# A change to a kernel

A Trainium2 kernel in raw Bass. Each change is traced through the code before it is run; then its result is given, and at the end why.

## The inputs

From the reference program:

~~~python
kernel_name = 'mk_gnn_preln_d2_gnn_r8_5f0a21'
~~~

The reference program's inputs, by name, type and shape:

~~~text
x: float32 [1250, 512]
src: int32 [20000]
dst: int32 [20000]
edge_type_2: int32 [20000]
node_vec1: float32 [1250, 1]
L0_gnn_f_w1: float32 [64, 16]
L0_gnn_f_b1: float32 [16]
L0_gnn_f_w2: float32 [16, 16]
L0_gnn_f_b2: float32 [16]
L0_gnn_s1_w: float32 [4, 16, 512]
L0_gnn_s1_b: float32 [4, 512]
L0_gnn_b1_w: float32 [4, 16, 512]
L0_gnn_b1_b: float32 [4, 512]
L0_gnn_wq: float32 [4, 512, 512]
L0_gnn_bq: float32 [4, 512]
L0_gnn_wk: float32 [4, 512, 512]
L0_gnn_bk: float32 [4, 512]
L0_gnn_wv: float32 [4, 512, 512]
L0_gnn_bv: float32 [4, 512]
L0_gnn_wo: float32 [4, 512, 512]
L0_gnn_bo: float32 [4, 512]
L0_gnn_s2_w: float32 [4, 16, 512]
L0_gnn_s2_b: float32 [4, 512]
L0_gnn_b2_w: float32 [4, 16, 512]
L0_gnn_b2_b: float32 [4, 512]
L0_gnn_m_w1: float32 [4, 512, 512]
L0_gnn_m_b1: float32 [4, 512]
L0_gnn_m_w2: float32 [4, 512, 512]
L0_gnn_m_b2: float32 [4, 512]
L1_gnn_basis1: float32 [30, 512, 512]
L1_gnn_att1: float32 [2, 30]
L1_gnn_gate_w1: float32 [2, 512, 1]
L1_gnn_root1: float32 [512, 512]
L1_gnn_bias1: float32 [512]
L1_gnn_basis2: float32 [30, 512, 512]
L1_gnn_att2: float32 [2, 30]
L1_gnn_gate_w2: float32 [2, 512, 1]
L1_gnn_root2: float32 [512, 512]
L1_gnn_bias2: float32 [512]
~~~

## The kernel

This version passes the check below. Parts that the changes do not touch are left out, as marked.

~~~python
import math
import concourse.bass as bass
from concourse import mybir
from contextlib import ExitStack
def gnn_kernel(nc, x_in, src, dst, edge_type, noise,
               f_w1, f_b1, f_w2, f_b2, s1_w, s1_b, b1_w, b1_b, wq, bq, wk, bk, wv, bv, wo, bo,
               s2_w, s2_b, b2_w, b2_b, m_w1, m_b1, m_w2, m_b2,
               basis1, att1, gate_w1, root1, bias1, basis2, att2, gate_w2, root2, bias2, out,
               edge_table, x_lat, score_bias, adj, rel_w, h_rgcn):
    fp32, f32r, bf16, f16 = mybir.dt.float32, mybir.dt.float32r, mybir.dt.bfloat16, mybir.dt.float16
    i32, i16 = mybir.dt.int32, mybir.dt.int16
    ALU, ACT, AX = mybir.AluOpType, mybir.ActivationFunctionType, mybir.AxisListType
    N, D = x_in.shape
    E = src.shape[0]
    T = 125
    NT = N // T
    W = 2 * T
    NP = N // W
# ... lines 19 to 34 left out
    R, B = att1.shape
# ... lines 36 to 38 left out
    with ctx:
# ... lines 40 to 62 left out
        large_flag = sb("large_flag", [1, 1], i32)
        BASE = (nc.sbuf_base + 63) // 64 * 64
        END = nc.sbuf_usable_end
        class Map:
            def __init__(self, at):
                self.at = at
            def __call__(self, name, shape, dt=fp32):
                size = 2 if dt in (bf16, f16, i16) else 4
                for n in shape[1:]:
                    size *= n
                t = nc.alloc_sbuf_tensor_at(name, shape, dt, offset=self.at)
                self.at += (size + 31) // 32 * 32
                assert self.at <= END, (name, self.at, END)
                return t
        m = Map(BASE)
        k_hi = m("k_hi", [128, H, SW], f32r)
        k_lo = m("k_lo", [128, H, SW], f32r)
        v_hi = m("v_hi", [T, NT, D], f32r)
        v_lo = m("v_lo", [T, NT, D], f32r)
        q_raw = m("q_raw", [128, H, N])
        SCRATCH0 = m.at
        cond3 = m("cond3", [96, N], f32r)
        SCRATCH = m.at
        TOP = END // 64 * 64 - 5 * 4 * D * 2
        m = Map(TOP)
        w_raw = m("w_raw", [128, 4, D])
# ... lines 89 to 106 stand in the diff
        pT_hi = [m(f"pT_hi{i}", [T, NT, W], f32r) for i in range(2)]
        pT_lo = [m(f"pT_lo{i}", [T, NT, W], f32r) for i in range(2)]
        prob = [m(f"prob{i}", [T, SW]) for i in range(3)]
        sbias = [[m(f"sbias{i}{a}", [T, SW]) for a in range(2)] for i in range(2)]
        assert m.at <= TOP
        m = Map(BASE)
        wo_hi, wo_lo = m("wo_hi", [128, 4, D], f32r), m("wo_lo", [128, 4, D], f32r)
        w1_hi, w1_lo = m("w1_hi", [128, 4, D], f32r), m("w1_lo", [128, 4, D], f32r)
        w2_hi, w2_lo = m("w2_hi", [128, 4, D], f32r), m("w2_lo", [128, 4, D], f32r)
        bo3, b23 = m("bo3", [128, D], f32r), m("b23", [128, D], f32r)
        row_raw = m("row_raw", [1, 2, D])
        assert m.at <= SCRATCH0 - 20000
# ... lines 119 to 132 stand in the diff
        self_term = m("self_term", [T, NT, D])
        wr_hi = [m(f"wr_hi{i}", [128, 4, D], f32r) for i in range(3)]
        wr_lo = [m(f"wr_lo{i}", [128, 4, D], f32r) for i in range(3)]
        RG = m.at
        w_rawr = m("w_rawr", [128, 4, D])
        rb3 = m("rb3", [128, D], f32r)
        rb_raw = m("rb_raw", [1, D])
        gw_hl = m("gw_hl", [128, 4, 2 * R], f32r)
        xr = m("xr", [T, 2, D])
        lr = m("lr", [T, 2, D])
        yr = m("yr", [T, 2, D])
        rT_hi = m("rT_hi", [128, 4, W], f32r)
        rT_lo = m("rT_lo", [128, 4, W], f32r)
        m = Map(RG)
        adj16 = [m(f"adj16{i}", [T, NB, T], i16) for i in range(2)]
        adj_hi = [m(f"adj_hi{i}", [T, NB, T], f32r) for i in range(2)]
        adj_lo = [m(f"adj_lo{i}", [T, NB, T], f32r) for i in range(2)]
        res = [m(f"res{i}", [T, D]) for i in range(2)]
        xres = m("xres", [T, D])
        m = Map(BASE)
        src_i, dst_i, typ_i = m("src_i", [128, EC], i32), m("dst_i", [128, EC], i32), m("typ_i", [128, EC], i32)
        dst_f, typ_f, tile_f = m("dst_f", [128, EC]), m("typ_f", [128, EC]), m("tile_f", [128, EC])
        bucket = m("bucket", [128, EC])
        bucket_id = m("bucket_id", [128, NB])
        mask = m("mask", [128, NB, EC], bf16)
        lower = m("lower", [128, 128], bf16)
# ... lines 159 to 171 left out
        ph = m("ph", [F2, N])
        ph_int = m("ph_int", [F2, N])
        freq_off = m("freq_off", [F2, 2])
        freq_i = m("freq_i", [F2, 1])
        fw1 = m("fw1", [F2, C])
        fw2 = m("fw2", [C, C])
        fb = m("fb", [C, 4])
        z1 = m("z1", [C, N])
        z2 = m("z2", [C, N])
        assert m.at <= SCRATCH0
        m = Map(SCRATCH)
        group_tile = m("group_tile", [1, NG], i32)
        table = m("table", [128, TC, 2])
        basis_t = [m(f"basis_t{i}", [4 * B, QL, D]) for i in range(3)]
        att_z = [m(f"att_z{l}", [4 * B, 15 + 128]) for l in range(2)]
        w_out = [m(f"w_out{i}", [128, D]) for i in range(2)]
        x0 = [m(f"x0{i}", [T, 2, D]) for i in range(NP)]
        m = Map(BASE)
        count = m("count", [T, NB, SW], i16)
        count_add = [m(f"count_add{i}", [T, SW], i16) for i in range(2)]
        node_no = m("node_no", [128, SW], f16)
        src_hot = [m(f"src_hot{i}", [128, 2, SW], bf16) for i in range(2)]
        dst_hot = [m(f"dst_hot{i}", [128, 2, 128], bf16) for i in range(2)]
        assert m.at <= SCRATCH0
        m = Map(SCRATCH)
        csum = [m(f"csum{i}", [T, NT, T]) for i in range(2)]
# ... lines 198 to 203 stand in the diff
                self.sem = ctx.enter_context(nc.semaphore(name))
                self.setup, self.layer, self.unit = setup, layer, unit
        def value(s, where, i):
            if isinstance(where, str):
                return ({"setup": 0, "final": s.setup + LAYERS * s.layer}[where] + i + 1) * s.unit
            return where * (s.layer * s.unit) + (s.setup + i + 1) * s.unit
        def wait(eng, s, where, i):
            eng.wait_ge(s.sem, value(s, where, i))
        pe_end = Signal("pe_end", 3, 3)
        act_end = Signal("act_end", 3, 3)
        dve_end = Signal("dve_end", 3, 3)
        pool_end = Signal("pool_end", 3, 3)
        ENDS = (pe_end, act_end, dve_end, pool_end)
# ... lines 217 to 227 stand in the diff
        mod_ps = Signal("mod_ps", 0, 20)
        y_ready = Signal("y_ready", 0, 20)
        yT_ps = Signal("yT_ps", 0, 20)
        yT_hi_done = Signal("yT_hi_done", 0, 20)
        yT_lo_done = Signal("yT_lo_done", 0, 20)
        w_in = Signal("w_in", 2, 6, 16)
        w_hi_done = Signal("w_hi_done", 1, 6)
        w_lo_done = Signal("w_lo_done", 1, 6)
        cols_ready = Signal("cols_ready", 0, 1)
        rows_in = Signal("rows_in", 0, 3, 16)
        rows_ready_l = Signal("rows_ready_l", 0, 2)
        k_ps = Signal("k_ps", 0, 20)
        q_ps = Signal("q_ps", 0, 20)
        v_ps = Signal("v_ps", 0, 10)
        k_hi_done = Signal("k_hi_done", 0, 20)
        k_lo_done = Signal("k_lo_done", 0, 20)
        q_done = Signal("q_done", 0, 20)
        v_hi_done = Signal("v_hi_done", 0, 10)
        v_lo_done = Signal("v_lo_done", 0, 10)
        sbias_in = [Signal(f"sbias_in{i}{a}", 0, 3 - i, 16) for i in range(2) for a in range(2)]
        q_hi_done = Signal("q_hi_done", 0, 20)
        q_lo_done = Signal("q_lo_done", 0, 20)
        s_ps = Signal("s_ps", 0, 40)
        masked = Signal("masked", 0, 40)
        negmax_ready = Signal("negmax_ready", 0, 40)
        exp_done = Signal("exp_done", 0, 40)
# ... lines 254 to 269 left out
        x_done = Signal("x_done", 0, 10)
        x_stored = [Signal(f"x_stored{i}", (3, 2)[i], (3, 2)[i], 16) for i in range(2)]
        def plain(name):
            return ctx.enter_context(nc.semaphore(name))
        (consts, edges_in, noise_in, fw_in, att_in, sp_passed, bias_cols_ps, table_filled, table_in, h0_ready) = map(plain, (
             "consts", "edges_in", "noise_in", "fw_in", "att_in", "sp_passed", "bias_cols_ps", "table_filled", "table_in", "h0_ready"))
# ... lines 276 to 287 left out
        adj_stored = [plain(f"adj_stored{i}") for i in range(2)]
# ... lines 289 to 306 left out
        for p in range(NP):
# ... lines 308 to 310 left out
            MLP_GROUPS += [(x_done, 2 * p), (x_done, 2 * p + 1)]
# ... lines 312 to 322 left out
        def pair_rows(a, p):
            return a[W * p:W * (p + 1), :].rearrange("(a t) d -> t a d", t=T)
        @block.sync
        def _(sp):
# ... lines 327 to 331 left out
            def load_w(where, index, w, n):
                if n or not isinstance(where, str):
                    wait(sp, w_lo_done, where, n - (1 if isinstance(where, str) else 2))
                    sp.sem_inc(sp_passed, 1)
# ... lines 336 to 350 left out
                             a.rearrange("l (c p) -> (l c) p", p=128)).then_inc(fw_in, 16)
            for l, a in enumerate((gate_w1, gate_w2)):
                r0 = 4 * LAYERS * H - 2 * R * 4 + R * 4 * l
                sp.dma_start(rows_all[r0:r0 + R * 4, :],
                             a.rearrange("r (c p) a -> (r c) (p a)", p=128)).then_inc(fw_in, 16)
            sp.wait_ge(att_zeroed, 2)
            for l, att in enumerate((att1, att2)):
                for r in range(R):
                    for ii in range(4):
                        col = 15 + 64 * r + 16 * ii
                        sp.dma_start(att_z[l][ii * B:(ii + 1) * B, col:col + 1],
                                     att[r, :].rearrange("(b a) -> b a", a=1)).then_inc(att_in, 16)
            sp.wait_ge(empty_ready, 1)
            sp.dma_start(edge_table.rearrange("(p c) k -> p (c k)", c=TC), empty[:]).then_inc(table_filled, 16)
            for n in range(NL):
                l, q0 = divmod(n * QL, Q)
                if n >= 3:
                    sp.wait_ge(basis_used, n - 2)
                rows = (basis1, basis2)[l].rearrange("b (i q) d -> i b q d", q=Q)
                for ii in range(4):
                    sp.dma_start(basis_t[n % 3][ii * B:(ii + 1) * B, :, :], rows[ii, :, q0:q0 + QL, :])\
                        .then_inc(basis_in[n % 3], 16)
            load_mods("setup", 0, ((s1_w, s1_b), (b1_w, b1_b)))
            load_w("setup", 0, wk, 0)
            sp.wait_ge(scattered, 16 * EC)
            sp.dma_start(table[:].rearrange("p c k -> p (c k)"),
# ... lines 377 to 382 stand in the diff
            load_w("setup", 0, wq, 1)
# ... lines 384 to 402 stand in the diff
                        if p >= 2:
                            wait(sp, masked, lay, 8 * (p - 2) + 6 + a)
# ... lines 405 to 411 stand in the diff
                        load_w(lay, lay, wo, 3)
# ... lines 413 to 419 stand in the diff
                wait(sp, mod_ready, lay, 0)
                sp.sem_inc(sp_passed, 1)
                load_mods(lay, following, ((s1_w, s1_b), (b1_w, b1_b)))
# ... lines 423 to 432 stand in the diff
            wait(sp, x_stored[1], "final", -1)
            for l, (root, bias) in enumerate(((root1, bias1), (root2, bias2))):
                if l:
                    for s in r_end:
                        sp.wait_ge(s, 2)
                    for i in range(2):
                        sp.wait_ge(r_out_stored[i], 16 * NT // 2)
                sp.dma_start(rb_raw[:], bias.rearrange("(a n) -> a n", a=1)).then_inc(r_small_in, 16)
                for n, w in enumerate((rel_w[l, 0, :, :], rel_w[l, 1, :, :], root)):
                    if n:
                        sp.wait_ge(r_w_lo, 3 * l + n)
                    sp.dma_start(w_rawr[:], w.rearrange("(c p) d -> p c d", p=128)).then_inc(r_w_in, 16)
                for p in range(NP):
                    if l == 0:
                        if p:
                            sp.wait_ge(r_x1_stored, 16 * p)
                        sp.dma_start(xr[:], pair_rows(x_in, p)).then_inc(r_x_in, 16)
                        sp.dma_start(lr[:], pair_rows(x_lat, p)).then_inc(r_x_in, 16)
                        sp.wait_ge(r_x1_ready, p + 1)
                        if p:
                            sp.wait_ge(r_h_ready, p)
                        sp.dma_start(pair_rows(x_lat, p), xr[:]).then_inc(r_x1_stored, 16)
                        sp.wait_ge(r_h_ready, p + 1)
                    else:
                        if p:
                            sp.wait_ge(r_hT_ps, 2 * (NP + p))
                        sp.dma_start(yr[:], pair_rows(h_rgcn, p)).then_inc(r_h_in, 16)
                for s in r_end:
                    sp.wait_ge(s, 2 * l + 1)
                for i in range(2):
                    sp.wait_ge(adj_stored[i], 16 * NT // 2)
                sp.wait_ge(r_x1_stored, 16 * NP)
                for t in range(NT):
# ... lines 466 to 469 left out
                    if l:
                        if t >= 1:
                            sp.wait_ge(r_res_ready, n)
                        sp.dma_start(xres[:], x_lat[T * t:T * (t + 1), :]).then_inc(r_xres_in, 16)
# ... lines 474 to 481 left out
        def _(pool):
# ... lines 483 to 492 left out
            pool.memset(ones_b[:], 1.0).then_inc(consts, 1)
            pool.memset(ident[:], 0.0).then_inc(consts, 1)
            pool.wait_ge(consts, 4)
            pool.affine_select(out=lower[:], in_=lower[:], compare_op=ALU.is_gt, fill=0.0, base=0,
                               pattern=[[1, 128]], channel_multiplier=-1).then_inc(consts, 1)
            pool.affine_select(out=ident[:], in_=ident[:], compare_op=ALU.not_equal, fill=1.0, base=0,
                               pattern=[[-1, 128]], channel_multiplier=1).then_inc(consts, 1)
            pool.iota(bucket_id[:], [[1, NB]], base=0, channel_multiplier=0,
                      allow_small_or_imprecise_dtypes=True).then_inc(consts, 1)
            pool.iota(group_no[:], [[1, NG]], base=0, channel_multiplier=0,
                      allow_small_or_imprecise_dtypes=True).then_inc(consts, 1)
            def inv_std(where, i):
                s = i % 2
                wait(pool, var_ready, where, i)
                pool.tensor_tensor(rstd[0:T, s, :], var_eps[0:T, s, :], neg_half[0:T, :], ALU.pow)\
                    .then_inc(rstd_ready.sem, 1)
            pool.wait_ge(rows_ready, 1)
            pool.wait_ge(table_filled, 16)
            for c in range(EC):
                pool.indirect_dma_start(edge_table, bass.IndirectOffsetOnAxis(ap=row_i[:, c:c + 1], axis=0),
                                        payload[:, c, :], None).then_inc(scattered, 16)
                if c % 12 == 11 and c // 12 < NP:
                    inv_std("setup", c // 12)
            pool.drain().then_inc(pool_end.sem, 1)
            phase_begins(pool, "setup", 0)
            pool.iota(node_no[:], [[1, SW]], base=0, channel_multiplier=0,
# ... lines 519 to 529 stand in the diff
                    wait(pool, inv_ready, lay, u)
                    pool.tensor_tensor(pool_slot[0:1, 1 + u % 8:2 + u % 8], pool_slot[0:1, 0:1], pool_slot[0:1, 0:1], ALU.mult)
                    pool.tensor_scalar(prob[u % 3][:, 0:SPLIT], prob[u % 3][:, 0:SPLIT], inv_den[0:T, u % 4:u % 4 + 1], None, ALU.mult)\
# ... lines 533 to 540 stand in the diff
                inv_std("final", p)
        @block.tensor
        def _(pe):
            pe.wait_ge(consts, 6)
            pe.wait_ge(mask_ready, 1)
            mask_f = mask[:].rearrange("p k c -> p (k c)")
            for c in range(NRC):
                if c >= 2:
                    pe.wait_ge(rank_out, c - 1)
                    pe.wait_ge(tot_out, c - 1)
                cols = mask_f[:, c * RC:(c + 1) * RC]
                pe.matmul(PS[:, c % 2, 0:RC], lower[:], cols, start=True, stop=True)
                pe.matmul(PS[:, 2 + c % 2, 0:RC], ones_b[:], cols, start=True, stop=True).then_inc(rank_ps, 1)
            pe.wait_ge(fw_in, 16 * 9)
            pe.transpose(PS[:, 7, 0:4 * LAYERS * H], rows_all[:], ident[0:4 * LAYERS * H, 0:4 * LAYERS * H])\
                .then_inc(bias_cols_ps, 1)
            pe.wait_ge(sin_done, 1)
            for j, (c0, cn) in enumerate(CH):
                z = pe.matmul(PS[0:C, 4 + j, 0:cn], fw1[:], ph[:, c0:c0 + cn], start=True, stop=True)
            z.then_inc(z1_ps, 1)
            pe.wait_ge(att_in, 16 * 2 * R * 4)
            pe.wait_ge(rank_out, NRC)
            for n in range(NW):
                if n == 4:
                    pe.wait_ge(silu_done, 1)
                    for j, (c0, cn) in enumerate(CH):
# ... lines 567 to 647 left out
            with pe.Fori(0, LAYERS) as lay:
# ... lines 649 to 651 left out
                for a in range(2):
                    transposed(lay, 0, 0, a, yt[0])
                for p in range(NP):
# ... lines 655 to 674 left out
                    if p + 1 < NP:
                        transposed(lay, 0, p + 1, 0, yt[(p + 1) % 2])
# ... lines 677 to 683 left out
                    if p + 1 < NP:
                        transposed(lay, 0, p + 1, 1, yt[(p + 1) % 2])
# ... lines 686 to 742 left out
                for a in range(2):
                    transposed(lay, 1, 0, a, ym[0])
                for p in range(NP):
# ... lines 746 to 758 left out
                    for a in range(2):
                        bank_free(pe, MLP_GROUPS, x_done, 2 * p + a, lay)
                        rows(bank_of(MLP_GROUPS, x_done, 2 * p + a), a, hT_hi, hT_lo, w2_hi, w2_lo, b23,
# ... lines 762 to 765 left out
                    if p + 1 < NP:
                        for a in range(2):
                            transposed(lay, 1, p + 1, a, ym[(p + 1) % 2])
# ... lines 769 to 833 left out
        def _(act):
# ... lines 835 to 837 left out
            for p in range(NP):
                act.dma_start(x0[p][:], pair_rows(x_in, p)).then_inc(x_loaded[p % 2].sem, 16)
# ... lines 840 to 849 left out
            for n in range(NW):
                l, q0 = divmod(16 * n, Q)
                if n == 8:
                    for p in range(NP):
                        act.wait_ge(h0_ready, p + 1)
                        act.dma_start(pair_rows(x_lat, p), x0[p][:]).then_inc(x_stored[p % 2].sem, 16)
# ... lines 856 to 861 left out
                    act.dma_start(rel_w[l, r, :, :].rearrange("(i q) d -> i q d", q=Q)[:, q0:q0 + 16, :],
                                  w_out[n % 2][64 * r:64 * (r + 1), :]).then_inc(w_stored[n % 2], 16)
            act.drain().then_inc(act_end.sem, 1)
            phase_begins(act, "setup", 0)
            def group_to_int(it, b, first):
                act.wait_ge(count_ps, 2 * it + (b + 1))
                if not first:
                    act.wait_ge(count_added, 2 * it + b)
                act.activation(count_add[b][:].rearrange("p (j s) -> p j s", j=3), PS[0:T, 3 * b:3 * b + 3, 0:SB], ACT.Copy)\
                    .then_inc(group_out, 1)
            for b in range(2):
                group_to_int(0, b, True)
            with act.Fori(1, NG // 2) as it:
                for b in range(2):
                    group_to_int(it, b, False)
            for i in range(2):
                act.wait_ge(w_stored[i], 16 * NW)
            wait(act, x_stored[0], "setup", (NP + 1) // 2 - 1)
            wait(act, x_stored[1], "setup", NP // 2 - 1)
            act.drain().then_inc(act_end.sem, 1)
            phase_begins(act, "setup", 1)
            for t in range(NT):
                if t >= 2:
                    act.wait_ge(adj_stored[t % 2], 16 * (t // 2))
                act.activation(count_t[t % 2][:], count[:, :, T * t:T * (t + 1)], ACT.Copy).then_inc(count_t_done, 1)
                act.wait_ge(cnt1_ready, t + 1)
                act.activation(cnt1[t % 2][:, 0:N], cnt1[t % 2][:, 0:N], ACT.Ln).then_inc(ln_done, 1)
                if t == 3:
                    w_high("setup", wk_hi, 0)
            act.drain().then_inc(act_end.sem, 1)
            def yT_high(lay, i, a, dst_t, before=None):
                wait(act, yT_ps, lay, i)
                if before:
                    before()
                act.activation(dst_t[:, :, T * a:T * (a + 1)],
                               PS[:, 2 + a, 0:4 * T].rearrange("p (c t) -> p c t", c=4), ACT.Copy)\
                    .then_inc(yT_hi_done.sem, 1)
            with act.Fori(0, LAYERS) as lay:
                phase_begins(act, lay, -1)
                yT_high(lay, 0, 0, yT_hi[0])
                yT_high(lay, 1, 1, yT_hi[0])
                w_high(lay, wq_hi, 1)
                w_high(lay, wv_hi, 2)
                wait(act, cols_ready, lay, 0)
                for p in range(NP):
                    cols = slice(W * p, W * (p + 1))
                    for c in range(4):
                        wait(act, k_ps, lay, 4 * p + c)
                        act.activation(k_hi[:, c, cols], PS[:, bank_of(QKV_GROUPS, k_lo_done, 4 * p + c), 0:W],
                                       ACT.Identity, bias=bk_col[:, c:c + 1]).then_inc(k_hi_done.sem, 1)
                    for c in range(4):
                        wait(act, q_ps, lay, 4 * p + c)
                        act.activation(q_raw[:, c, cols], PS[:, bank_of(QKV_GROUPS, q_done, 4 * p + c), 0:W],
                                       ACT.Identity, bias=bq_col[:, c:c + 1]).then_inc(q_done.sem, 1)
                    for a in range(2):
                        if p + 1 < NP and a == 0:
                            if p >= 1:
# ... lines 919 to 1043 left out
        def _(v):
            links = {"setup": 0, "layer": 0, "final": 0}
            def link(ins, where):
                kind = where if isinstance(where, str) else "layer"
                ins.then_inc(chain.sem, 1)
                wait(v, chain, where, links[kind])
                links[kind] += 1
            def norm_stats(where, i, x):
                s = i % 2
                for a in range(2):
                    last = v.bn_stats(bn[0:T, a, :], x[:, a, :])
                link(last, where)
                v.memset(wait_slot[0:1, 0:1], 0.0)
                for a in range(2):
                    last = v.bn_aggr(mv[0:T, s, 2 * a:2 * a + 2], bn[0:T, a, :])
                link(last, where)
                v.tensor_scalar(var_eps[0:T, s, :], mv[0:T, s, 1:4:2], EPS, None, ALU.add).then_inc(var_ready.sem, 1)
            def norm_apply(where, i, x, y):
                s = i % 2
                wait(v, rstd_ready, where, i)
                for a in range(2):
                    last = v.tensor_scalar(y[:, a, :], x[:, a, :], mv[0:T, s, 2 * a:2 * a + 1], rstd[0:T, s, a:a + 1],
                                           ALU.subtract, ALU.mult)
                last.then_inc(x_used.sem, 1)
                wait(v, x_used, where, i)
# ... lines 1069 to 1076 left out
            link(v.tensor_copy(typ_f[:], typ_i[:]), "setup")
            link(v.tensor_scalar(tile_f[:], dst_f[:], 1.0 / T, 0.5 / T - 0.5, ALU.mult, ALU.add), "setup")
            link(v.tensor_scalar(tile_f[:], tile_f[:], MAGIC, None, ALU.add), "setup")
            link(v.tensor_scalar(tile_f[:], tile_f[:], MAGIC, None, ALU.subtract), "setup")
            v.scalar_tensor_tensor(payload[:, :, 1], tile_f[:], -float(T), dst_f[:], ALU.mult, ALU.add)
            link(v.tensor_scalar(typ_f[:], typ_f[:], 0.0, float(NT), ALU.not_equal, ALU.mult), "setup")
            link(v.tensor_tensor(bucket[:], typ_f[:], tile_f[:], ALU.add), "setup")
# ... lines 1084 to 1088 left out
            link(v.tensor_copy(freq_off[:, 0:1], freq_i[:].bitcast(i32)), "setup")
            link(v.tensor_scalar(freq_off[:, 1:2], freq_off[:, 0:1], F2 / 2 - 0.5, 0.25, ALU.is_gt, ALU.mult), "setup")
            link(v.scalar_tensor_tensor(freq_off[:, 0:1], freq_off[:, 1:2], -2.0 * F2, freq_off[:, 0:1],
                                        ALU.mult, ALU.add), "setup")
            link(v.tensor_scalar(freq_off[:, 0:1], freq_off[:, 0:1], 1.0, 1.0 / 16, ALU.add, ALU.mult), "setup")
            link(v.tensor_scalar(ph[:], ph[:], freq_off[:, 0:1], freq_off[:, 1:2], ALU.mult, ALU.add), "setup")
            link(v.tensor_scalar(ph_int[:], ph[:], MAGIC, None, ALU.add), "setup")
            link(v.tensor_scalar(ph_int[:], ph_int[:], MAGIC, None, ALU.subtract), "setup")
            link(v.tensor_tensor(ph[:], ph[:], ph_int[:], ALU.subtract), "setup")
# ... lines 1098 to 1110 left out
                link(v.tensor_copy(b_t[:, :, 0:step], a_t[:, :, 0:step]), "setup")
# ... lines 1112 to 1114 left out
            link(v.tensor_tensor(other[:], incl[:], tot[:], ALU.subtract), "setup")
            link(v.tensor_scalar(grp[:], incl[:, :, EC - 1], GE - 1.0, 1.0 / GE, ALU.add, ALU.mult), "setup")
            link(v.tensor_scalar(grp[:], grp[:], 0.5 / GE - 0.5, MAGIC, ALU.add, ALU.add), "setup")
            link(v.tensor_scalar(grp[:], grp[:], MAGIC, None, ALU.subtract), "setup")
            link(v.tensor_reduce(large[:], grp[0:1, :], AX.X, ALU.max), "setup")
# ... lines 1120 to 1124 left out
                link(v.tensor_copy(b_t[:, 0:step], g_t[:, 0:step]), "setup")
# ... lines 1126 to 1129 left out
            link(v.tensor_reduce(group_no[:], group_ge[:], AX.X, ALU.add), "setup")
            v.tensor_scalar(group_tile[:], group_no[:], NB - 1.0, None, ALU.min)
            link(v.tensor_tensor(grp[:], ends[:], grp[:], ALU.subtract), "setup")
            link(v.tensor_scalar(grp[:], grp[:], float(GE), None, ALU.mult), "setup")
            link(v.tensor_tensor(rank[:], rank[:], other[:], ALU.add), "setup")
            link(v.tensor_tensor(rank[:], rank[:], grp[:].unsqueeze(2).to_broadcast([128, NB, EC]), ALU.add), "setup")
            link(v.tensor_tensor(rank[:], rank[:], mask[:], ALU.mult), "setup")
            link(v.tensor_reduce(pos[:], rank[:].rearrange("p k c -> p c k"), AX.X, ALU.add), "setup")
            link(v.tensor_scalar(pos_hi[:], pos[:], 1.0 / 128, 1.0 / 256 - 0.5, ALU.mult, ALU.add), "setup")
            link(v.tensor_scalar(pos_hi[:], pos_hi[:], MAGIC, None, ALU.add), "setup")
            link(v.tensor_scalar(pos_hi[:], pos_hi[:], MAGIC, -(128.0 * TC - 1), ALU.subtract, ALU.mult), "setup")
            link(v.scalar_tensor_tensor(pos[:], pos[:], float(TC), pos_hi[:], ALU.mult, ALU.add), "setup")
            v.tensor_copy(row_i[:], pos[:]).then_inc(rows_ready, 1)
            v.wait_ge(z1_exp, 1)
            link(v.tensor_scalar(z2[:], z2[:], 1.0, None, ALU.add), "setup")
# ... lines 1145 to 1149 left out
            wait(v, x_loaded[0], "setup", (NP + 1) // 2 - 1)
            wait(v, x_loaded[1], "setup", NP // 2 - 1)
            for p in range(NP):
                norm_stats("setup", p, x0[p])
                norm_apply("setup", p, x0[p], x0[p])
# ... lines 1155 to 1209 left out
            phase_begins(v, "setup", 1)
            for i in range(2):
                v.memset(cnt0[i][:, N:SW], NONE)
            def add_log(t):
                v.wait_ge(ln_done, t + 1)
                v.scalar_tensor_tensor(cnt0[t % 2][:, 0:N], cnt1[t % 2][:, 0:N], 1.0 / SCALE, cnt0[t % 2][:, 0:N],
                                       ALU.mult, ALU.add).then_inc(sbias_ready, 1)
            def both_relations(t):
                if t >= 2:
                    v.wait_ge(csumT_ps, t - 1)
                n = slice(T * t, T * (t + 1))
                v.tensor_tensor(csum[t % 2][:], count[:, 0:NT, n], count[:, NT:NB, n], ALU.add).then_inc(csum_ready, 1)
            both_relations(0)
            for t in range(NT):
                if t + 1 < NT:
                    both_relations(t + 1)
                v.wait_ge(csumT_ps, t + 1)
                if t >= 2:
                    v.wait_ge(sbias_stored[t % 2], 16 * (t // 2))
                    v.wait_ge(sbias_ready, t - 1)
                k0 = 3 * (t % 2)
                for ps, c0, c1 in ((PS[0:T, k0:k0 + 2, 0:4 * T], 0, 8 * T), (PS[0:T, k0 + 2, 0:2 * T], 8 * T, N)):
                    def part(x):
                        return x[:, c0:c1].rearrange("p (b s) -> p b s", b=2) if c0 == 0 else x[:, c0:c1]
                    v.tensor_scalar(part(cnt0[t % 2]), ps, 0.0, NONE, ALU.is_equal, ALU.mult)
                    last = v.tensor_scalar(part(cnt1[t % 2]), ps, 1.0, None, ALU.max)
# ... lines 1236 to 1241 stand in the diff
                    split_mods("setup", 0)
            add_log(NT - 1)
            v.drain().then_inc(dve_end.sem, 1)
            def split_row(where, row3, raw):
                link(v.memset(row3[:].bitcast(fp32), 0.0), where)
                link(v.tensor_copy(row3[0:1, :], raw), where)
                return v.tensor_tensor(row3[32:33, :], raw, row3[0:1, :].bitcast(fp32), ALU.subtract)
            def modulate(lay, i, a, y):
                wait(v, mod_ps, lay, i)
                link(v.scalar_tensor_tensor(y[:, a, :], PS[0:T, 0, :], 1.0, y[:, a, :], ALU.add, ALU.mult), lay)
                v.tensor_tensor(y[:, a, :], PS[0:T, 1, :], y[:, a, :], ALU.add).then_inc(y_ready.sem, 1)
            def yT_low(lay, i, a, hi, lo):
                wait(v, yT_hi_done, lay, i)
                n = slice(T * a, T * (a + 1))
                v.tensor_tensor(lo[:, :, n], PS[:, 2 + a, 0:4 * T].rearrange("p (c t) -> p c t", c=4),
                                hi[:, :, n].bitcast(fp32), ALU.subtract).then_inc(yT_lo_done.sem, 1)
            with v.Fori(0, LAYERS) as lay:
                phase_begins(v, lay, -1)
                for c in (k_hi, k_lo):
                    v.memset(c[:, :, N:SW].bitcast(fp32), 0.0)
# ... lines 1262 to 1270 stand in the diff
                    yT_low(lay, a, a, yT_hi[0], yT_lo[0])
                wait(v, rows_in, lay, 0)
                split_row(lay, bv3, bv_raw[:]).then_inc(rows_ready_l.sem, 1)
                w_low(lay, wq_lo, wq_hi, 1)
                w_low(lay, wv_lo, wv_hi, 2)
                wait(v, cols_ready, lay, 0)
                for p in range(NP):
# ... lines 1278 to 1286 stand in the diff
                        v.scalar_tensor_tensor(k_lo[:, c, cols], PS[:, bank_of(QKV_GROUPS, k_lo_done, 4 * p + c), 0:W],
                                               bk_col[:, c:c + 1], k_hi[:, c, cols].bitcast(fp32), ALU.add, ALU.subtract)\
                            .then_inc(k_lo_done.sem, 1)
                    if p + 1 < NP:
                        modulate(lay, 2 * p + 3, 1, yt[nxt])
                        if p >= 1:
                            wait(v, v_ps, lay, 2 * p - 1)
                        yT_low(lay, 2 * p + 2, 0, yT_hi[nxt], yT_lo[nxt])
                    for a in range(2):
                        wait(v, v_hi_done, lay, 2 * p + a)
                        v.tensor_tensor(v_lo[:, 2 * p + a, :], PS[0:T, bank_of(QKV_GROUPS, v_lo_done, 2 * p + a), :],
                                        v_hi[:, 2 * p + a, :].bitcast(fp32), ALU.subtract).then_inc(v_lo_done.sem, 1)
                    if p + 1 < NP:
                        yT_low(lay, 2 * p + 3, 1, yT_hi[nxt], yT_lo[nxt])
                v.drain().then_inc(dve_end.sem, 1)
                phase_begins(v, lay, 0)
                def q_low(i):
                    wait(v, q_hi_done, lay, i)
                    p, h = divmod(i, 4)
                    v.tensor_tensor(q_lo[:, h, :], q_raw[:, h, W * p:W * (p + 1)], q_hi[:, h, :].bitcast(fp32),
                                    ALU.subtract).then_inc(q_lo_done.sem, 1)
                def masking(i, a):
                    p, u = i // 4, 2 * i + a
                    wait(v, s_ps, lay, u)
                    if i % 4 == 0:
                        wait(v, sbias_in[2 * (p % 2) + a], lay, p // 2)
# ... lines 1313 to 1329 left out
                    u = 2 * i + a
                    wait(v, pT_hi_done, lay, u)
                    n = slice(T * a, T * (a + 1))
                    v.tensor_tensor(pT_lo[i % 2][:, 0:8, n].rearrange("p (b c) t -> p b c t", b=2),
                                    PS[0:T, 3:5, 0:4 * T].rearrange("p b (c t) -> p b c t", c=4),
                                    pT_hi[i % 2][:, 0:8, n].rearrange("p (b c) t -> p b c t", b=2).bitcast(fp32), ALU.subtract)
                    v.tensor_tensor(pT_lo[i % 2][:, 8:10, n], PS[0:T, 5, 0:2 * T].rearrange("p (c t) -> p c t", c=2),
                                    pT_hi[i % 2][:, 8:10, n].bitcast(fp32), ALU.subtract).then_inc(pT_lo_done.sem, 1)
                q_low(0)
                q_low(1)
                for i in range(4 * NP + 1):
                    for a in range(2):
                        if i < 4 * NP:
                            masking(i, a)
                        if i >= 1:
                            pT_low(i - 1, a)
                        if i < 4 * NP:
                            inverse(i, a)
                        if a == 0 and 2 <= i + 1 < 4 * NP:
                            q_low(i + 1)
                    if i == 4:
                        split_mods(lay, 0)
                v.drain().then_inc(dve_end.sem, 1)
                phase_begins(v, lay, 1)
                def o_low(p):
                    wait(v, oT_hi_done, lay, p)
# ... lines 1356 to 1370 stand in the diff
                link(split_row(lay, bo3, row_raw[0:1, 0, :]), lay)
                split_row(lay, b23, row_raw[0:1, 1, :]).then_inc(rows_ready_l.sem, 1)
                o_low(1)
                add_attention(0)
                for a in range(2):
                    modulate(lay, 2 * NP + a, a, ym[0])
                w_low(lay, w1_lo, w1_hi, 4)
                for a in range(2):
                    yT_low(lay, 2 * NP + a, a, zT_hi, zT_lo)
                w_low(lay, w2_lo, w2_hi, 5)
                for p in range(NP):
                    if p + 1 < NP:
                        add_attention(p + 1)
                    for c in range(4):
                        wait(v, h_done, lay, 4 * p + c)
                        v.tensor_tensor(hT_lo[:, c, :], hT[:, c, :], hT_hi[:, c, :].bitcast(fp32), ALU.subtract)\
                            .then_inc(h_lo_done.sem, 1)
                    if p + 2 < NP:
                        o_low(p + 2)
                    if p + 1 < NP:
# ... lines 1391 to 1397 stand in the diff
                            modulate(lay, 2 * NP + 2 * p + 3, 1, ym[(p + 1) % 2])
# ... lines 1399 to 1404 stand in the diff
                        split_mods(lay, 1)
                v.drain().then_inc(dve_end.sem, 1)
            phase_begins(v, "final", -1)
            for l in range(2):
                if l:
                    v.wait_ge(r_end[0], 2)
                    v.wait_ge(r_end[1], 2)
                v.wait_ge(r_small_in, 16 * (l + 1))
                gw = cols_all[:, 3, R * 4 * l:R * 4 * (l + 1)].rearrange("p (r c) -> p c r", c=4)
                link(split_row("final", rb3, rb_raw[:]), "final")
                link(v.tensor_copy(gw_hl[:, :, 0:R], gw), "final")
                v.tensor_tensor(gw_hl[:, :, R:2 * R], gw, gw_hl[:, :, 0:R].bitcast(fp32), ALU.subtract)\
                    .then_inc(r_rows_ready, 1)
                for n in range(3):
                    v.wait_ge(r_w_hi, 3 * l + n + 1)
                    v.tensor_tensor(wr_lo[n][:], w_rawr[:], wr_hi[n][:].bitcast(fp32), ALU.subtract).then_inc(r_w_lo, 1)
                for p in range(NP):
                    if l == 0:
                        v.wait_ge(r_x_in, 32 * (p + 1))
                        v.tensor_tensor(xr[:], xr[:], lr[:], ALU.add).then_inc(r_x1_ready, 1)
                        v.wait_ge(r_x1_ready, p + 1)
                        norm_stats("final", p, xr)
                        if p:
                            v.wait_ge(r_hT_ps, 2 * p)
                        norm_apply("final", p, xr, yr)
                        v.tensor_scalar(yr[:], yr[:], 0.0, None, ALU.max).then_inc(r_h_ready, 1)
# ... lines 1431 to 1480 left out
            assert (links["setup"], links["layer"]) == (chain.setup, chain.layer), links
# ... lines 1482 to 1489 left out
_SCRATCH = [("edge_table", (25088, 2)), ("x_lat", (1250, 512)), ("score_bias", (10, 125, 1254)),
# ... lines 1491 to 1512 left out
~~~

## The check

Each version is built for the chip and then run in the instruction-level simulator with its race detector on. The run must end, and the outputs must be finite and agree with the reference within bounds. A version can fail by a data race, a semaphore race, a deadlock, NaN or inf, wrong values, a read of memory that it has not written, or a refusal by the build. The simulator fills memory that was never written with NaN and refuses most reads of bytes that still belong to an earlier tile.

## Change 1, to the kernel above

~~~diff
--- before.py
+++ after.py
@@ -89,18 +89,19 @@
         mod3 = [m("scale3", [96, D], f32r), m("bias3", [96, D], f32r)]
         mod_raw = [m("scale_raw", [17, D]), m("bias_raw", [17, D])]
         x_first = m("x_first", [T, 2, D])
-        m = Map(TOP - 2 * 4 * 4 * D)
+        AHEAD = TOP - 2 * 4 * 4 * D - 3 * 4 * 2 * D
+        m = Map(AHEAD)
+        x_slot = [x_first, m("x_second", [T, 2, D])]
+        yt = [m(f"yt{i}", [T, 2, D]) for i in range(2)]
         wk_hi, wk_lo = m("wk_hi", [128, 4, D], f32r), m("wk_lo", [128, 4, D], f32r)
         m = Map(SCRATCH)
         wq_hi, wq_lo = m("wq_hi", [128, 4, D], f32r), m("wq_lo", [128, 4, D], f32r)
         wv_hi, wv_lo = m("wv_hi", [128, 4, D], f32r), m("wv_lo", [128, 4, D], f32r)
         bv3 = m("bv3", [128, D], f32r)
         bv_raw = m("bv_raw", [1, D])
-        xt = [x_first, m("xt1", [T, 2, D])]
-        yt = [m(f"yt{i}", [T, 2, D]) for i in range(2)]
         yT_hi = [m(f"yT_hi{i}", [128, 4, W], f32r) for i in range(2)]
         yT_lo = [m(f"yT_lo{i}", [128, 4, W], f32r) for i in range(2)]
-        assert m.at <= TOP - 2 * 4 * 4 * D
+        assert m.at <= AHEAD
         m = Map(SCRATCH)
         q_hi = m("q_hi", [128, H, W], f32r)
         q_lo = m("q_lo", [128, H, W], f32r)
@@ -119,14 +120,13 @@
         m = Map(SCRATCH)
         oT_hi = [m(f"oT_hi{i}", [128, 4, W], f32r) for i in range(2)]
         oT_lo = [m(f"oT_lo{i}", [128, 4, W], f32r) for i in range(2)]
-        xm = [x_first, m("xm1", [T, 2, D])]
         ym = [m(f"ym{i}", [T, 2, D]) for i in range(2)]
         zT_hi = m("zT_hi", [128, 4, W], f32r)
         zT_lo = m("zT_lo", [128, 4, W], f32r)
         hT = m("hT", [128, 4, W])
         hT_hi = m("hT_hi", [128, 4, W], f32r)
         hT_lo = m("hT_lo", [128, 4, W], f32r)
-        assert m.at <= TOP - 2 * 4 * 4 * D
+        assert m.at <= AHEAD
         m = Map(BASE)
         msg_hi = [m(f"msg_hi{r}", [T, NT, D], f32r) for r in range(R)]
         msg_lo = [m(f"msg_lo{r}", [T, NT, D], f32r) for r in range(R)]
@@ -198,6 +198,7 @@
         cnt1 = [m(f"cnt1{i}", [T, SW]) for i in range(2)]
         cnt0 = [m(f"cnt0{i}", [T, SW]) for i in range(2)]
         count_t = [m(f"count_t{i}", [T, NB, T], i16) for i in range(2)]
+        assert m.at <= AHEAD
         PS = ctx.enter_context(nc.psum_tensor("PS", [128, 8, 512], fp32))
         class Signal:
             def __init__(self, name, setup=0, layer=0, unit=1):
@@ -217,11 +218,13 @@
         def phase_begins(eng, where, i):
             for s in ENDS:
                 wait(eng, s, where, i)
-        x_loaded = [Signal(f"x_loaded{i}", (3, 2)[i], (6, 4)[i], 16) for i in range(2)]
-        var_ready = Signal("var_ready", 5, 10)
-        rstd_ready = Signal("rstd_ready", 5, 10)
-        x_used = Signal("x_used", 5, 10)
-        chain = Signal("chain", 58, 89)
+        x_loaded = [Signal(f"x_loaded{i}", (4, 3)[i], (5, 3)[i], 16) for i in range(2)]
+        var_ready = Signal("var_ready", 7, 10)
+        rstd_ready = Signal("rstd_ready", 7, 10)
+        x_used = Signal("x_used", 7, 10)
+        MLP_NORM = (3, 4, 6, 8, 9)
+        NEXT_NORM = (5, 7)
+        chain = Signal("chain", 62, 89)
         const_ready = Signal("const_ready")
         mod_raw_in = Signal("mod_raw_in", 1, 2, 64)
         mod_ready = Signal("mod_ready", 1, 2)
@@ -377,6 +380,10 @@
                          edge_table.rearrange("(p c) k -> p (c k)", c=TC)).then_inc(table_in, 16)
             for t in range(NT):
                 sp.wait_ge(count_t_done, t + 1)
+                if t == 0:
+                    for p in range(2):
+                        wait(sp, x_stored[p], "setup", (3, 2)[p] - 1)
+                        sp.dma_start(x_slot[p][:], pair_rows(x_lat, p)).then_inc(x_loaded[p].sem, 16)
                 sp.dma_start(adj[t, :, :, :], count_t[t % 2][:]).then_inc(adj_stored[t % 2], 16)
                 sp.wait_ge(sbias_ready, t + 1)
                 sp.dma_start(score_bias[t, :, :], cnt0[t % 2][:]).then_inc(sbias_stored[t % 2], 16)
@@ -384,19 +391,19 @@
             for i in range(2):
                 sp.wait_ge(sbias_stored[i], 16 * NT // 2)
             with sp.Fori(0, LAYERS) as lay:
-                def load_x(tiles, p):
-                    sp.dma_start(tiles[p % 2][:], pair_rows(x_lat, p)).then_inc(x_loaded[p % 2].sem, 16)
+                def load_x(p):
+                    sp.dma_start(x_slot[p % 2][:], pair_rows(x_lat, p)).then_inc(x_loaded[p % 2].sem, 16)
                 phase_begins(sp, lay, -1)
                 for p in range(2):
                     wait(sp, x_stored[p], lay, -1)
                     sp.sem_inc(sp_passed, 1)
-                for p in range(2):
-                    load_x(xt, p)
+                for p in range(2, 4):
+                    load_x(p)
                 sp.dma_start(bv_raw[:], bv[bass.ds(lay, 1), :]).then_inc(rows_in.sem, 16)
                 load_w(lay, lay, wv, 2)
-                for p in range(2, NP):
-                    wait(sp, x_used, lay, p - 2)
-                    load_x(xt, p)
+                for p in range(4, NP):
+                    wait(sp, x_used, lay, p - 4)
+                    load_x(p)
                 phase_begins(sp, lay, 0)
                 for p in range(NP):
                     for a in range(2):
@@ -405,7 +412,7 @@
                         sp.dma_start(sbias[p % 2][a][:], score_bias[2 * p + a, :, :])\
                             .then_inc(sbias_in[2 * (p % 2) + a].sem, 16)
                     if p == 1:
-                        load_x(xm, 0)
+                        load_x(0)
                         wait(sp, mod_ready, lay, -1)
                         sp.sem_inc(sp_passed, 1)
                         load_mods(lay, lay, ((s2_w, s2_b), (b2_w, b2_b)))
@@ -413,7 +420,7 @@
                 phase_begins(sp, lay, 1)
                 sp.dma_start(row_raw[0:1, 0, :], bo[bass.ds(lay, 1), :]).then_inc(rows_in.sem, 16)
                 sp.dma_start(row_raw[0:1, 1, :], m_b2[bass.ds(lay, 1), :]).then_inc(rows_in.sem, 16)
-                load_x(xm, 1)
+                load_x(1)
                 load_w(lay, lay, m_w1, 4)
                 load_w(lay, lay, m_w2, 5)
                 following = (lay + 1) % LAYERS
@@ -423,10 +430,13 @@
                 load_w(lay, following, wk, 6)
                 for p in range(NP):
                     wait(sp, x_done, lay, 2 * p + 1)
-                    sp.dma_start(pair_rows(x_lat, p), xm[p % 2][:]).then_inc(x_stored[p % 2].sem, 16)
+                    sp.dma_start(pair_rows(x_lat, p), x_slot[p % 2][:]).then_inc(x_stored[p % 2].sem, 16)
                     if p + 2 < NP:
                         wait(sp, x_stored[p % 2], lay, p // 2)
-                        load_x(xm, p + 2)
+                        if p < 2:
+                            sp.sem_inc(sp_passed, 1)
+                            wait(sp, x_used, lay, NEXT_NORM[p])
+                        load_x(p + 2)
                 load_w(lay, following, wq, 7)
             phase_begins(sp, "final", -1)
             wait(sp, x_stored[0], "final", -1)
@@ -519,11 +529,13 @@
                       allow_small_or_imprecise_dtypes=True).then_inc(node_no_ready, 1)
             pool.drain().then_inc(pool_end.sem, 1)
             phase_begins(pool, "setup", 1)
+            for p in range(2):
+                inv_std("setup", NP + p)
             pool.drain().then_inc(pool_end.sem, 1)
             with pool.Fori(0, LAYERS) as lay:
                 phase_begins(pool, lay, -1)
-                for p in range(NP):
-                    inv_std(lay, p)
+                for i in range(3):
+                    inv_std(lay, i)
                 pool.drain().then_inc(pool_end.sem, 1)
                 phase_begins(pool, lay, 0)
                 for u in range(8 * NP):
@@ -533,8 +545,8 @@
                         .then_inc(normed.sem, 1)
                 pool.drain().then_inc(pool_end.sem, 1)
                 phase_begins(pool, lay, 1)
-                for p in range(NP):
-                    inv_std(lay, NP + p)
+                for i in range(3, 10):
+                    inv_std(lay, i)
                 pool.drain().then_inc(pool_end.sem, 1)
             phase_begins(pool, "final", -1)
             for p in range(NP):
@@ -1236,6 +1248,11 @@
                 last.then_inc(cnt1_ready, 1)
                 if t:
                     add_log(t - 1)
+                if t in (2, 3):
+                    p = t - 2
+                    wait(v, x_loaded[p], "setup", (3, 2)[p])
+                    norm_stats("setup", NP + p, x_slot[p])
+                    norm_apply("setup", NP + p, x_slot[p], yt[p])
                 if t == 4:
                     w_low("setup", wk_lo, wk_hi, 0)
                 if t == 6:
@@ -1262,9 +1279,6 @@
                 for b, col in enumerate((bk_col, bq_col, b1_col)):
                     last = v.tensor_copy(col[:], cols_all[:, b, bass.ds(H * lay, H)])
                 last.then_inc(cols_ready.sem, 1)
-                wait(v, x_loaded[0], lay, 0)
-                norm_stats(lay, 0, xt[0])
-                norm_apply(lay, 0, xt[0], yt[0])
                 for a in range(2):
                     modulate(lay, a, a, yt[0])
                 for a in range(2):
@@ -1278,9 +1292,10 @@
                     cols = slice(W * p, W * (p + 1))
                     nxt = (p + 1) % 2
                     if p + 1 < NP:
-                        wait(v, x_loaded[nxt], lay, (p + 1) // 2)
-                        norm_stats(lay, p + 1, xt[nxt])
-                        norm_apply(lay, p + 1, xt[nxt], yt[nxt])
+                        if p:
+                            wait(v, x_loaded[nxt], lay, (p + 1) // 2 - 1)
+                            norm_stats(lay, p - 1, x_slot[nxt])
+                            norm_apply(lay, p - 1, x_slot[nxt], yt[nxt])
                         modulate(lay, 2 * p + 2, 0, yt[nxt])
                     for c in range(4):
                         wait(v, k_hi_done, lay, 4 * p + c)
@@ -1356,15 +1371,15 @@
                     v.tensor_tensor(oT_lo[p % 2][:], q_raw[:, :, W * p:W * (p + 1)], oT_hi[p % 2][:].bitcast(fp32),
                                     ALU.subtract).then_inc(oT_lo_done.sem, 1)
                 def add_attention(p):
-                    x = xm[p % 2]
-                    wait(v, x_loaded[p % 2], lay, (3, 2)[p % 2] + p // 2)
+                    x = x_slot[p % 2]
+                    wait(v, x_loaded[p % 2], lay, (2, 1)[p % 2] + p // 2)
                     for a in range(2):
                         wait(v, wo_ps, lay, 2 * p + a)
                         v.tensor_tensor(x[:, a, :], PS[0:T, bank_of(MLP_GROUPS, x_added, 2 * p + a), :], x[:, a, :],
                                         ALU.add).then_inc(x_added.sem, 1)
                     wait(v, x_added, lay, 2 * p + 1)
-                    norm_stats(lay, NP + p, x)
-                    norm_apply(lay, NP + p, x, ym[p % 2])
+                    norm_stats(lay, MLP_NORM[p], x)
+                    norm_apply(lay, MLP_NORM[p], x, ym[p % 2])
                 o_low(0)
                 w_low(lay, wo_lo, wo_hi, 3)
                 wait(v, rows_in, lay, 2)
@@ -1391,7 +1406,7 @@
                         modulate(lay, 2 * NP + 2 * p + 2, 0, ym[(p + 1) % 2])
                     for a in range(2):
                         wait(v, w2_ps, lay, 2 * p + a)
-                        x = xm[p % 2]
+                        x = x_slot[p % 2]
                         v.tensor_tensor(x[:, a, :], PS[0:T, bank_of(MLP_GROUPS, x_done, 2 * p + a), :], x[:, a, :],
                                         ALU.add).then_inc(x_done.sem, 1)
                         if a == 0 and p + 1 < NP:
@@ -1399,6 +1414,10 @@
                     if p + 1 < NP:
                         for a in range(2):
                             yT_low(lay, 2 * NP + 2 * p + 2 + a, a, zT_hi, zT_lo)
+                    if p < 2:
+                        wait(v, x_done, lay, 2 * p + 1)
+                        norm_stats(lay, NEXT_NORM[p], x_slot[p])
+                        norm_apply(lay, NEXT_NORM[p], x_slot[p], yt[p])
                     if p == NP - 2:
                         w_low(lay, wk_lo, wk_hi, 6)
                         wait(v, mod_ps, lay, 4 * NP - 1)
~~~

### Trace

1. Hunks in order.
- Maps: `AHEAD = TOP - 2*4*4*D - 3*4*2*D`; `x_second`, `yt0`, `yt1` and wk_hi/wk_lo lie there; `xt` becomes `x_slot`; the bound tightens to AHEAD.
- MLP map: `xm` goes, bound AHEAD. Setup phase 1 map: new assert.
- Signals: x_loaded (4,3)/(5,3); var_ready, rstd_ready, x_used 7/10; MLP_NORM, NEXT_NORM; chain 62/89.
- SP setup: at t == 0 loads pairs 0 and 1 from x_lat.
- SP layer: phase -1 loads pairs 2, 3, 4; `load_x(0)` in attention; `load_x(1)` and the refill loop in the MLP, with an x_used wait for p < 2.
- Pool: two setup inv_std; 3 then 7 per layer.
- DVE setup: norms 5 and 6 at t = 2, 3. DVE layer: norms of pairs 0, 1 leave phase -1; MLP norms renumbered; two next-layer norms follow x_done.

2. Space. D = 512. x_second 4096 + yt 8192 = 12288 = 3*4*2*D; wk 16384 ends at TOP. Phase -1 lost exactly 12288 bytes of tiles and its bound fell by 12288, so its slack is unchanged. The MLP map lost 4096 and its bound fell 12288. It now holds oT 16000, ym 8192, zT 8000, hT and its halves 12000: 44192 above SCRATCH. Phase -1 from the same SCRATCH holds 32768 + 2048 + 2048 + 16000 = 52864 and fits under the same AHEAD, so 44192 fits. Setup phase 1: csum 10048, cnt1 and cnt0 about 10048 each, count_t about 10048 with NB near 20: about 40200, also below 52864.

3. Who else occupies AHEAD..TOP? Attention tiles may reach TOP, over x_second and yt. Phase -1's last use of them is before its ends; `load_x(1)` follows `phase_begins(sp, lay, 1)`; `load_x(0)` goes to x_first above TOP. yt is next written in the MLP, after DVE's own `phase_begins(v, lay, 1)`. sbias loads are met by masking's waits before the DVE end. No live overlap.

4. Setup loads. Could x_slot overlay x0 or basis_t of phase 0? SP issues only after count_t_done ≥ 1, and that copy follows ACT's `phase_begins(act, "setup", 1)`. ACT waited for w_stored and both x_stored before its end. Data: pair p from x_lat needs the stores: value of x_stored[0] "setup",2 is 48 (pairs 0, 2, 4), x_stored[1] "setup",1 is 32 (pairs 1, 3). Full counts, so the data landed.

5. x_loaded. Setup slot 0: three x0 loads, then x_slot: four; slot 1: two plus one: three. DVE waits index 3 (64) and 2 (48), the full counts. Earlier increments were awaited before x0 was normed. Layer slot 0: pairs 2, 4, 0, 2, 4, five; slot 1: pairs 3, 1, 3, three. Phase -1 waits: p=1 slot 0 index 0; p=2 slot 1 index 0; p=3 slot 0 index 1. MLP: `(2, 1)[p % 2] + p // 2` gives 2, 1, 3, 2, 4 for pairs 0..4. All agree. Are two loads ever in flight on one semaphore? Pair 4 waits x_used index 0 (norm of pair 2, after its load was met). Refills follow the x_done of the slot's previous pair. None among the `x_slot` loads.

6. Norm numbering. DVE order per layer: 0, 1, 2 in phase -1; add_attention(0) 3; p=0: add_attention(1) 4, next 5; p=1: 6, 7; p=2: 8; p=3: 9. Strictly rising, and Pool runs 0..2 then 3..9 in the same phases. Setup: 0..4 then 5, 6, seven. The shared slots s = i % 2: setup 6 and layer 0 both use s = 0. Does Pool overwrite rstd while norm 6 reads it? norm_apply ends with `wait(v, x_used, where, i)`, and Pool's next write needs a later var_ready. Ordered.

7. Chain. norm_stats makes two links. Setup gains 4: 58 + 4 = 62. A layer drops 4 in phase -1 and gains 4 in the MLP: 89. Indices follow trace order, so the assert holds.

8. The removed block in phase -1 carried `wait x_loaded[0]` and the norm of pair 0. Who writes yt before `modulate(lay, a, a, yt[0])`? For lay 0, setup t=2; for later layers, MLP p=0. Both precede a DVE drain and end. yt[1] is first modulated at p=0 (nxt = 1), written at setup t=3 or MLP p=1. The first norm of phase -1 is at p=1, pair 2 into yt[0]; PE's transposes of pair 0 read yt[0], and DVE has passed yT_low 0 and 1, whose yT_hi_done follows yT_ps. At p=2 pair 3 goes to yt[1] after yT_low 2 and 3 in p=0. Closed.

9. Next-layer norm in the MLP. `wait(v, x_done, lay, 2 * p + 1)` follows both adds, so bn_stats reads finished data, the DRAIN alone not making that read safe by the Trainium skill's VectorE page. SP's store only reads the slot at the same time. The refill of pair p+2 waits x_stored and `x_used, NEXT_NORM[p]`: value 7 + 10*lay + 6 for p=0, and + 8 for p=1. The slot is therefore free of both readers. For p=2 no next norm reads slot 0; norm 6 and the adds precede x_done index 5.

10. Does that wait close a cycle? SP at p=0 waits norm 5; DVE reaches norm 5 after add_attention(1) (`load_x(1)` issued before the loop), w2_ps 0, 1 and yT_low. Nothing there needs SP's loop. add_attention(2) at p=1 needs pair 2, released after norm 5, already passed. add_attention(3) at p=2 needs pair 3, released after norm 7 at p=1. p=3 needs pair 4, after x_done 5 at p=2. w_low index 6 at p=3 uses wk, loaded before the loop; wq index 7 follows the loop. Progress holds.

11. Layer start. SP loads pairs 2 and 3 over slots holding pairs 4 and 3. Stores are awaited: x_stored lay,-1 totals 3 + 3*lay and 2 + 2*lay. DVE's last accesses precede its end. `load_x(0)` in attention overwrites pair 4 after its norm, and x_lat pair 0 is already stored. The values are those normed early, since the same MLP result was both stored and normed.

12. Last layer and final. The extra norms write unused finite yt. Could final tiles overwrite x_second while pair 3's store is in flight? SP waits both x_stored before rb_raw, w_rawr and xr loads; DVE's rb3 and gw_hl follow r_small_in. Ordered. Final norms use 7 + 10*LAYERS + p + 1, after all earlier counts. Some ACT and PE lines of the final part are left out.

13. Added setup norms: DVE at t=2 waits a load SP issued after t=0, and Pool is in its setup phase 1 serving index 5. SP's issue at t=0 needs only count_t_done and finished stores. No cycle with sbias_stored.

14. No fault was found. The riskiest new access is the refill of x_slot[p] in the MLP beside the early norm and the store; `wait(sp, x_used, lay, NEXT_NORM[p])` with the x_stored wait closes it. The forecast is a pass.

Verdict before the run: it passes the check (chance of passing: 88 in 100).

### Result

The version failed with a data race.

~~~text
RaceCondition: Single-core race (core 0)
WRITE(yT_hi0_72) without proper synchronization with prior op READ(count_t1_201) that updates adj_stored1 to 80, but this WRITE only waited on adj_stored1 >= 64. The prior op is SDMA packets on HWDGE queue of SP (qSPDynamicHW) engines 0,1,2,3,4 (#187 on engine 0).
Prior Instruction I-446 :  SP DMACopy wait:S[count_t_done]>=10 out=[dt.int16@adj_set+2812500:[[2500, 125], [1, 2500]]] in=[dt.int16@count_t1_201_set:[[2500, 125], [1, 2500]]] queue=qSPDynamicHW mode=Copy oob_is_err=True cce_op=AluOpType.bypass single_packet=False ant_dge_precooked=True  update:S[adj_stored1]+=16
Current Instruction I-8149 : ACT Activation wait:S[yT_ps]>=R[Activation_tmp_8146] out=[dt.float32r@yT_hi0_72_set:[[1000, 128], [250, 4], [1, 125]]] in=[dt.float32@PS_set+1024:[[4096, 128], [1, 500]], 0, 1, 0] func=ActivationFunctionType.Copy  update:S[yT_hi_done]++1
~~~

## Trying a fix

ACT's write of yT_hi0 meets SP's last store from count_t1 (t = 9, adj_stored1 to 80); the writer is covered only to 64, from ACT's wait before refilling that tile. With NT = 10, count_t1 lies at SCRATCH + 35168 to 40192. Moving xt1 and yt out of the phase -1 map pulled yT_hi0 down from 49152 to 36864. The removed `wait(v, x_loaded[0], lay, 0)` had also tied the first modulate to an SP load issued after SP's sbias_stored waits; now yt[0] is ready in setup and nothing ties this path to SP past those waits. SP has no end signal. A repair must complete both adj stores before the layers begin. ACT's setup end suits: every engine awaits it, and it covers count_t0 as well. cnt0 meets only wv tiles, loaded after SP's waits.

~~~diff
--- before.py
+++ after.py
@@ -901,4 +901,6 @@
                 if t == 3:
                     w_high("setup", wk_hi, 0)
+            for i in range(2):
+                act.wait_ge(adj_stored[i], 16 * NT // 2)
             act.drain().then_inc(act_end.sem, 1)
             def yT_high(lay, i, a, dst_t, before=None):
~~~

Each adj_stored semaphore receives five stores, so 80 is the full count. ACT has then seen both count_t reads complete before act_end, and phase_begins carries that order to every layer write. SP issues the stores without awaiting this ACT end; its remaining needs are count_t_done and sbias_ready, whose Ln work ACT has already issued, so no cycle forms. No signal count or address changes. The remaining risk is a second fault in later layers or the final part. Chance of passing: 88 in 100.

The patched version passed the check.

The run confirms that waiting for both `adj_stored` counts before ACT's end removes the race; the patched version was not run on a chip. The patch cures the fault and keeps the change, but ACT's setup end now waits for the last stores. "A repair must complete both adj stores" asks too much: `count_t1`'s, before the first `yT_high`, would do. "cnt0 meets only wv tiles" holds for phase -1; later tiles also start from SCRATCH.

## Why change 1 failed

The rule comes from the code: `phase_begins` waits only on `ENDS`, which hold no SP signal. A phase may reuse bytes that a DMA reads once that DMA, or a later one on the same rings, has been awaited by the writing engine, or by another engine whose later signal the writer awaits.

Before the change `yT_hi0` lay above `count_t1`, and its first write came after an x load that SP issued past its `sbias_stored` waits.

The Trainium skill's DMA page gives the completion semaphore as the author's ordering. On a chip the store could therefore copy `yT_hi0` bytes into `adj`; harm is possible, though not run.

The trace in hindsight. Step 2 stopped too early, at a sentence that is true but covers only the fit: "Phase -1 lost exactly 12288 bytes of tiles and its bound fell by 12288, so its slack is unchanged." It summed sizes and did not ask where the tiles after the removed ones now start. Step 3 compared occupants only for AHEAD..TOP, so its "No live overlap." left the tiles placed from SCRATCH unchecked. Step 8 checked who writes and reads `yt`, not whose bytes `yT_hi` had inherited, so its "Closed." was too strong. Step 14 then wrongly named the refill of `x_slot[p]` as the riskiest new access.

Step 2 had put the end of the setup map at about 40200. Adding wq, wv, `bv3` and `bv_raw` gives the new start of `yT_hi0`, inside that map. The printed waits on `adj_stored` were ACT's `16 * (t // 2)` and SP's in the final part; neither covers t = 9 before layer 0.

In the passing kernel `xt1` lay over `count_t1`. SP issued its load after waiting for the t = 9 `score_bias` store, which follows the `adj` store on the same queue with the same 125 rows, likely why the checker accepted it. Step 8 listed the removed `wait x_loaded[0]` without noting that it also placed DVE behind those SP waits.

To carry over. When tiles are removed from the middle of a hand-placed map, recompute the start of every tile after them and find the earlier phase's occupant. Its last DMA read must be ordered before the new writer, especially where a load moved earlier used to supply that order.
